# Graph attention with residual and layer norm: shorter prologue, regrouped softmax reciprocals, and rescheduled bias, moments and tail work

A Trainium2 kernel in raw Bass, reviewed for correctness before it was run.

## The reference

~~~python
import numpy as np
import jax
import jax.numpy as jnp
def _softmax(x, axis=-1):
    return jax.nn.softmax(x, axis=axis)
def _gelu(x):
    return jax.nn.gelu(x, approximate=True)
def _silu(x):
    return jax.nn.silu(x)
def _sigmoid(x):
    return jax.nn.sigmoid(x)
def _layernorm(x, axis=-1, eps=1e-05):
    m = jnp.mean(x, axis=axis, keepdims=True)
    v = jnp.var(x, axis=axis, keepdims=True)
    return (x - m) / jnp.sqrt(v + eps)
def _scatter_add(tgt, idx, src, axis=0):
    return tgt.at[idx].add(src)
def _segment_sum(src, seg, n):
    return jax.ops.segment_sum(src, seg, n)
kernel_name = 'mk_adj_resnorm_d1_adj_r2_406f9f'
def setup_inputs(seed: int=0):
    np.random.seed(seed)
    _w = jnp.asarray
    def _rec_inputs():
        import jax
        import jax.numpy as jnp
        _gk = jax.random.key(seed)
        x = -0.0001538 + 1 * jax.random.normal(jax.random.fold_in(_gk, 1), (32, 256, 384), jnp.float32)
        _a = jax.random.bernoulli(jax.random.fold_in(_gk, 2), 0.0078125, (32, 256, 256))
        _af = _a.astype(jnp.float32)
        _af = _af * jax.random.uniform(jax.random.fold_in(_gk, 3), (32, 256, 256), jnp.float32, 0.05, 0.999992)
        adj = _af
        return (x, adj)
    x, adj = _rec_inputs()
    def _L0_gnn_setup():
        import jax, jax.numpy as jnp
        import numpy as np
        B, N, D, H = (8, 512, 384, 12)
        HD = D // H
        def _split_heads(x):
            b, n, _ = x.shape
            return x.reshape(b, n, H, HD).transpose(0, 2, 1, 3)
        key = jax.random.key(seed)
        ks = jax.random.split(key, 10)
        input_graph = jax.random.normal(ks[0], (B, N, D), dtype=jnp.float32)
        u = jax.random.uniform(ks[1], (B, N, N), dtype=jnp.float32)
        keep = jax.random.uniform(ks[2], (B, N, N)) < 0.15
        adj = jnp.where(keep, u, 0.0)
        s = 1.0 / np.sqrt(D)
        Wq = jax.random.normal(ks[3], (D, D), dtype=jnp.float32) * s
        bq = jnp.zeros((D,), dtype=jnp.float32)
        Wk = jax.random.normal(ks[4], (D, D), dtype=jnp.float32) * s
        bk = jnp.zeros((D,), dtype=jnp.float32)
        Wv = jax.random.normal(ks[5], (D, D), dtype=jnp.float32) * s
        bv = jnp.zeros((D,), dtype=jnp.float32)
        beta = jnp.asarray(0.1, dtype=jnp.float32)
        return {'input_graph': input_graph, 'adj': adj, 'Wq': Wq, 'bq': bq, 'Wk': Wk, 'bk': bk, 'Wv': Wv, 'bv': bv, 'beta': beta}
    _L0_gnn_all = _L0_gnn_setup()
    _L0_gnn_in = {k: v for k, v in _L0_gnn_all.items() if k in ('Wq', 'bq', 'Wk', 'bk', 'Wv', 'bv', 'beta')}
    del _L0_gnn_all
    return {'x': x, 'adj': adj, 'L0_gnn_Wq': _L0_gnn_in['Wq'], 'L0_gnn_bq': _L0_gnn_in['bq'], 'L0_gnn_Wk': _L0_gnn_in['Wk'], 'L0_gnn_bk': _L0_gnn_in['bk'], 'L0_gnn_Wv': _L0_gnn_in['Wv'], 'L0_gnn_bv': _L0_gnn_in['bv'], 'L0_gnn_beta': _L0_gnn_in['beta']}
def reference(x, adj, L0_gnn_Wq, L0_gnn_bq, L0_gnn_Wk, L0_gnn_bk, L0_gnn_Wv, L0_gnn_bv, L0_gnn_beta):
    import jax
    import jax.numpy as jnp
    def _L0_gnn_ref(input_graph, adj, Wq, bq, Wk, bk, Wv, bv, beta):
        import jax, jax.numpy as jnp
        import numpy as np
        B, N, D, H = (8, 512, 384, 12)
        HD = D // H
        def _split_heads(x):
            b, n, _ = x.shape
            return x.reshape(b, n, H, HD).transpose(0, 2, 1, 3)
        q = _split_heads(input_graph @ Wq + bq)
        k = _split_heads(input_graph @ Wk + bk)
        v = _split_heads(input_graph @ Wv + bv)
        scores = jnp.einsum('bhqd,bhkd->bhqk', q, k) / jnp.sqrt(jnp.asarray(HD, input_graph.dtype))
        adj_e = adj[:, None, :, :]
        scores = scores + beta * adj_e
        scores = jnp.where(adj_e > 0, scores, jnp.asarray(-9000000000000000.0, scores.dtype))
        probs = jax.nn.softmax(scores, axis=-1)
        out = jnp.einsum('bhqk,bhkd->bhqd', probs, v)
        return out.transpose(0, 2, 1, 3).reshape(input_graph.shape[0], input_graph.shape[1], D)
    x = _layernorm(x + _L0_gnn_ref(x, adj, L0_gnn_Wq, L0_gnn_bq, L0_gnn_Wk, L0_gnn_bk, L0_gnn_Wv, L0_gnn_bv, L0_gnn_beta), axis=-1)
    return x
_drawn_inputs = setup_inputs
def setup_inputs(seed=0):
    import zlib
    import numpy as np
    out = dict(_drawn_inputs(seed))
    spreads = {'L0_gnn_bq': (0.0, 0.322), 'L0_gnn_bk': (0.0, 0.8), 'L0_gnn_bv': (0.0, 0.1)}
    factors = {}
    for name, (base, spread) in spreads.items():
        noise = np.random.default_rng([zlib.crc32(name.encode()), seed]).standard_normal(out[name].shape)
        drawn = base * np.exp(spread * noise) if base else spread * noise
        out[name] = jnp.asarray(drawn.astype(out[name].dtype))
    for name, factor in factors.items():
        out[name] = (out[name] * factor).astype(out[name].dtype)
    return out
~~~

## The kernel before

This version passed the check below.

~~~python
from contextlib import ExitStack
import concourse.bass as bass
from concourse import mybir
F32 = mybir.dt.float32
F32R = mybir.dt.float32r
I32 = mybir.dt.int32
ALU = mybir.AluOpType
ACT = mybir.ActivationFunctionType
P = 128
MASKED = -9.0e15
BIG = 3.0e38
EPS = 1e-5
RSQRT_SEED = 0x5F3759DF
NEWTON = 3
WARM = 16
DMA = 16
def graph_attention_program(nc, x, adj, wq, bq, wk, bk, wv, bv, beta, out):
    B, N, D = x.shape
    HD = 32
    H = D // HD
    T = N // P
    C = D // P
    G = D // P
    J = P // HD
    NH = 4
    NX = 5
    XB = 6
    HV = 10
    NJ = 4
    NP = 4
    CHAIN = 4 * NEWTON + 2
    scale = float(HD) ** -0.5
    def block_heads(n):
        return HV if n < B - 2 else 2 * J if n == B - 2 else 0
    def by_blocks(n, h):
        return h < block_heads(n)
    def jobs_of(n, h):
        if n < B - 1:
            jobs = {
                0: (("O", 0, n - 2),),
                1: (("X", 0, n + 2), ("K", 0, n + 1)),
                2: (("G", 0, n - 2), ("Q", 0, n + 1)),
                3: (("K", 1, n + 1),),
                4: (("O", 1, n - 2),),
                5: (("X", 1, n + 2), ("Q", 1, n + 1)),
                6: (("G", 1, n - 2), ("Q", 2, n + 1)),
                7: (("V", 0, n + 1),),
                8: (("O", 2, n - 2),),
                9: (("X", 2, n + 2), ("K", 2, n + 1)),
                10: (("G", 2, n - 2),),
                11: (("V", 1, n + 1),),
            }
        else:
            jobs = {
                0: (("O", 0, n - 2),),
                1: (("O", 1, n - 2),),
                2: (("G", 0, n - 2), ("O", 2, n - 2)),
                3: (("G", 1, n - 2),),
                4: (("G", 2, n - 2),),
                5: (("O", 0, n),),
                7: (("G", 0, n), ("O", 0, n - 1)),
                8: (("O", 1, n - 1),),
                9: (("G", 0, n - 1), ("O", 2, n - 1)),
                10: (("G", 1, n - 1), ("O", 1, n)),
                11: (("G", 2, n - 1),),
            }
        turn = () if by_blocks(n, h) else (("T", h, n),)
        return turn + tuple(job for job in jobs.get(h, ()) if 0 <= job[2] < B)
    first_jobs = tuple(("X", c, 0) for c in range(C))
    first_jobs += tuple(("Q", g, 0) for g in range(G)) + (("K", 0, 0),)
    second_jobs = tuple(("K", g, 0) for g in range(1, G))
    second_jobs += tuple(("V", t, 0) for t in range(T)) + tuple(("X", c, 1) for c in range(C))
    last_jobs = (("O", 2, B - 1), ("G", 1, B - 1), ("G", 2, B - 1))
    ring = [*first_jobs, *second_jobs, *(job for n in range(B) for h in range(H) for job in jobs_of(n, h)), *last_jobs]
    place = {job: r for r, job in enumerate(ring)}
    turned_before = [0]
    for step in range(B * H):
        turned_before.append(turned_before[-1] + (not by_blocks(step // H, step % H)))
    heads_slot = {job[1:]: i % 2 for i, job in enumerate([job for job in ring if job[0] == "O"])}
    def on_act(job):
        return job[0] in "QKVXO" or (job[0] == "T" and (job[2] < B - 1 or job[1] % 2 == 1))
    def on_dve(job):
        return job[0] in "XG" or (job[0] == "T" and not on_act(job))
    act_taken, dve_taken = [0], [0]
    for job in ring:
        act_taken.append(act_taken[-1] + on_act(job))
        dve_taken.append(dve_taken[-1] + on_dve(job))
    x_v = x.rearrange("b (t p) d -> b p t d", p=P)
    adj_v = adj.rearrange("b (t p) k -> b p t k", p=P)
    out_v = out.rearrange("b (t p) d -> b p t d", p=P)
    ctx = ExitStack()
    with ctx:
        def sb(name, shape, dt=F32):
            return ctx.enter_context(nc.sbuf_tensor(name, shape, dt))
        def sem(name):
            return ctx.enter_context(nc.semaphore(name))
        blocks = sb("blocks", [P, 2, 2 * J, HV, T, HD])
        w_raw = blocks[:, 1, :, :, :, :].rearrange("p k h t q -> p (k h t q)")[:, 0:3 * C * D].rearrange(
            "p (n c d) -> p n c d", n=3, c=C)
        w_high = sb("w_high", [P, 3, C, D], F32R)
        w_low = sb("w_low", [P, 3, C, D], F32R)
        qk_bias = sb("qk_bias", [P, 2, G])
        bv_row = sb("bv_row", [P, D])
        beta_col = sb("beta_col", [P, 1])
        ident = sb("ident", [P, P])
        x_sb = sb("x_sb", [P, XB, T, D])
        adj_sb = sb("adj_sb", [P, T, N])
        bias_sb = sb("bias_sb", [P, 2, T, N])
        xt_high = sb("xt_high", [P, 2, C, N], F32R)
        xt_low = sb("xt_low", [P, 2, C, N], F32R)
        qk = sb("qk", [P, 2, 2, G, N])
        v_sb = sb("v_sb", [P, 4, T, D])
        neg_scores = sb("neg_scores", [P, T * NH, N])
        neg_max = sb("neg_max", [P, 2, T, H])
        probs = sb("probs", [P, T * NX, N])
        row_sum = sb("row_sum", [P, 2, T, H])
        inv_sum = sb("inv_sum", [P, 3, T, H])
        probs_t = sb("probs_t", [P, NP, T, N])
        shuffled = sb("shuffled", [P, 2, T, J, HV, T, HD])
        heads_t = sb("heads_t", [P, 2, N])
        att = sb("att", [P, 3, T, D])
        stats = sb("stats", [P, 2, T, 6])
        mean_var = sb("mean_var", [P, 2, T, 2])
        var_eps = sb("var_eps", [P, T])
        rstd = sb("rstd", [P, T])
        nt_a = sb("nt_a", [P, T])
        nt_b = sb("nt_b", [P, T])
        nt_c = sb("nt_c", [P, T])
        shift = sb("shift", [P, T])
        last_stats = sb("last_stats", [P, 2 * T, 6])
        last_mean_var = sb("last_mean_var", [P, 2 * T, 2])
        last_var, last_rstd, last_a, last_b, last_shift = (
            sb(f"last_{name}", [P, 2 * T]) for name in ("var", "rstd", "a", "b", "shift"))
        def bank(name):
            return ctx.enter_context(nc.psum_tensor(name, [P, 512], F32))
        s_bank = [bank(f"s_bank{j}") for j in range(J)]
        j_bank = [bank(f"j_bank{n}") for n in range(NJ)]
        w_in = [sem(f"w_in{n}") for n in range(3)]
        qk_bias_in = sem("qk_bias_in")
        small_in = sem("small_in")
        x_in = [sem(f"x_in{n}") for n in range(XB)]
        adj_in = sem("adj_in")
        out_done = [sem(f"out_done{n}") for n in range(3)]
        ident_zero = sem("ident_zero")
        ident_ready = sem("ident_ready")
        bias_scaled = sem("bias_scaled")
        w_high_ready = sem("w_high_ready")
        w_low_ready = sem("w_low_ready")
        job_ready = sem("job_ready")
        taken_a = sem("taken_a")
        taken_v = sem("taken_v")
        scores_ready = sem("scores_ready")
        max_ready = sem("max_ready")
        exp_ready = sem("exp_ready")
        blocks_ready = sem("blocks_ready")
        shuffled_in = [sem(f"shuffled_in{n}") for n in range(2)]
        inv_ready = sem("inv_ready")
        not_edge_ready = sem("not_edge_ready")
        adj_beta_ready = sem("adj_beta_ready")
        bias_ready = sem("bias_ready")
        res_ready = sem("res_ready")
        y_ready = sem("y_ready")
        stats_ready = sem("stats_ready")
        moments_ready = sem("moments_ready")
        var_ready = sem("var_ready")
        chain = sem("chain")
        normed = sem("normed")
        last_chain = sem("last_chain")
        last_shift_ready = sem("last_shift_ready")
        last_normed_v = sem("last_normed_v")
        last_normed_a = sem("last_normed_a")
        passed_v, passed_p = sem("passed_v"), sem("passed_p")
        def wait(eng, s, value):
            if value > 0:
                eng.wait_ge(s, value)
        def wait_taken(eng, r):
            wait(eng, taken_a, act_taken[r + 1])
            wait(eng, taken_v, dve_taken[r + 1])
        def wait_job(eng, job):
            eng.wait_ge(job_ready, place[job] + 1)
        def att_of(n):
            if n < B - 1:
                return att[:, n % 3, :, :]
            return shuffled[:, n % 2, :, :, :, :, :].rearrange("p k a h t q -> p (k a h t q)")[:, 0:T * D].rearrange(
                "p (t d) -> p t d", t=T)
        def place_of(n, h):
            if n == B - 1 and h < HV:
                half = blocks[:, n % 2, :, :, :, :].rearrange("p k h t q -> p (k h t q)")
                return half[:, h * T * N:(h + 1) * T * N].rearrange("p (k q) -> p k q", k=T)
            if h < HV:
                done = x_sb[:, (n - XB + h - 2 * J + 2) % XB, :, :].rearrange("p t d -> p (t d)")
                return done[:, 0:T * N].rearrange("p (k q) -> p k q", k=T)
            return probs_t[:, ((H - HV) * n + h - HV) % NP, :, :]
        def wait_place(eng, n, h):
            if n == B - 1 and h < HV:
                eng.wait_ge(shuffled_in[n % 2], n // 2 * J * J * DMA)
            elif h < HV:
                eng.wait_ge(y_ready, n - XB + h - 2 * J + 3)
            elif n >= NP // (H - HV):
                wait_job(eng, ("O", h // J, n - NP // (H - HV)))
        def wait_probs_free(eng, s):
            if s >= NX:
                before = s - NX
                if by_blocks(before // H, before % H):
                    wait(eng, blocks_ready, before + 1 - turned_before[before])
                else:
                    wait_job(eng, ("T", before % H, before // H))
        block = ctx.enter_context(nc.Block())
        @block.sync
        def _(sp):
            def load_w(n):
                sp.dma_start(w_raw[:, n, :, :], (wq, wk, wv)[n].rearrange("(c p) n -> p c n", p=P)).then_inc(w_in[n], DMA)
            def load_x(n):
                wait(sp, y_ready, n - XB + 1)
                sp.dma_start(x_sb[:, n % XB, :, :], x_v[n]).then_inc(x_in[n % XB], DMA)
            def load_adj(n):
                wait(sp, bias_ready, n)
                sp.dma_start(adj_sb[:, :, :], adj_v[n]).then_inc(adj_in, DMA)
            def shuffle(n):
                heads = block_heads(n)
                sp.wait_ge(blocks_ready, HV * n + heads)
                if n >= 2:
                    wait_job(sp, ("O", 2, n - 2))
                for c in range(J):
                    for a in range(J):
                        src = blocks[HD * a:HD * (a + 1), n % 2, c:2 * J:J, 0:heads, :, :]
                        sp.dma_start(shuffled[HD * c:HD * (c + 1), n % 2, :, a, 0:heads, :, :], src).then_inc(shuffled_in[n % 2], DMA)
            def store(n):
                sp.wait_ge(normed, T * (n + 1))
                sp.dma_start(out_v[n], att[:, n % 3, :, :]).then_inc(out_done[n % 3], DMA)
            load_x(0)
            load_w(0)
            load_w(1)
            load_adj(0)
            sp.wait_ge(w_in[0], DMA)
            load_w(2)
            load_x(1)
            load_adj(1)
            load_x(2)
            load_x(3)
            load_adj(2)
            for n in range(B - 1):
                shuffle(n)
                if n + 3 < B:
                    load_adj(n + 3)
                if n >= 3:
                    store(n - 3)
                if n + 4 < B:
                    load_x(n + 4)
            store(B - 4)
            store(B - 3)
            for i, n in ((0, B - 2), (1, B - 1)):
                sp.wait_ge(last_normed_v, i + 1)
                sp.dma_start(out_v[n, :, 0, :], att_of(n)[:, 0, :]).then_inc(out_done[n % 3], DMA)
                sp.wait_ge(last_normed_a, i + 1)
                sp.dma_start(out_v[n, :, 1, :], att_of(n)[:, 1, :]).then_inc(out_done[n % 3], DMA)
            for n in (B - 3, B - 2, B - 1):
                sp.wait_ge(out_done[n % 3], DMA * (n // 3 + (T if n >= B - 2 else 1)))
        @block.tensor
        def _(pe):
            def project(kind, a, n, b):
                if a == 0 and n == 0:
                    pe.wait_ge(w_high_ready, C + "QKV".index(kind))
                wait(pe, taken_v, dve_taken[place["X", C - 1, n] + 1])
                q = "QKV".index(kind)
                m = 0
                for wp, xp in ((w_high, xt_high), (w_high, xt_low), (w_low, xt_high)):
                    if wp is w_low and n == 0:
                        pe.wait_ge(w_low_ready, C + q)
                    for c in range(C):
                        if kind == "V":
                            mm = pe.matmul(b[:, 0:D], xp[:, n % 2, c, a * P:(a + 1) * P], wp[:, q, c, :],
                                           start=(m == 0), stop=(m == 3 * C - 1))
                        else:
                            mm = pe.matmul(b[:, 0:N], wp[:, q, c, a * P:(a + 1) * P], xp[:, n % 2, c, :],
                                           start=(m == 0), stop=(m == 3 * C - 1))
                        m += 1
                return mm
            def turn_x(c, n, b):
                if c == 0:
                    pe.wait_ge(x_in[n % XB], (n // XB + 1) * DMA)
                for t in range(T):
                    mm = pe.transpose(b[:, t * P:(t + 1) * P], x_sb[:, n % XB, t, c * P:(c + 1) * P], ident[:, :])
                return mm
            def values(g, n, b):
                if n < B - 1:
                    pe.wait_ge(shuffled_in[n % 2], (n // 2 + 1) * J * J * DMA)
                if not by_blocks(n, J * g + J - 1):
                    wait_taken(pe, place["T", J * g + J - 1, n])
                wait(pe, taken_a, act_taken[place["V", T - 1, n] + 1])
                for k in range(T):
                    for j in range(J):
                        h = J * g + j
                        if by_blocks(n, h):
                            probs_k = shuffled[:, n % 2, k, :, h, :, :]
                        else:
                            probs_k = place_of(n, h)[:, k, :]
                            if n < B - 1:
                                probs_k = probs_k.rearrange("p (t a q) -> p a t q", t=T, a=J)
                        mm = pe.matmul(b[HD * j:HD * (j + 1), 0:N], v_sb[:, n % 4, k, h * HD:(h + 1) * HD],
                                       probs_k, start=(k == 0), stop=(k == T - 1))
                return mm
            def turn_heads(g, n, b):
                wait(pe, taken_a, act_taken[place["O", g, n] + 1])
                for t in range(T):
                    mm = pe.transpose(b[:, t * P:(t + 1) * P], heads_t[:, heads_slot[g, n], t * P:(t + 1) * P], ident[:, :])
                return mm
            def turn(h, n, b):
                s = H * n + h
                pe.wait_ge(exp_ready, T * (s + 1))
                for t in range(T):
                    for k in range(T):
                        mm = pe.transpose(b[:, k * N + t * P:k * N + (t + 1) * P],
                                          probs[:, (T * s + t) % (T * NX), k * P:(k + 1) * P], ident[:, :])
                return mm
            def run(job):
                kind, a, n = job
                r = place[job]
                b = j_bank[r % NJ]
                if r >= NJ:
                    wait_taken(pe, r - NJ)
                if kind == "T":
                    mm = turn(a, n, b)
                elif kind == "X":
                    mm = turn_x(a, n, b)
                elif kind == "O":
                    mm = values(a, n, b)
                elif kind == "G":
                    mm = turn_heads(a, n, b)
                else:
                    mm = project(kind, a, n, b)
                mm.then_inc(job_ready, 1)
            def scores(n, g):
                wait_taken(pe, place["K", g, n])
                wait(pe, max_ready, T * (H * n + J * g))
                for t in range(T):
                    for j in range(J):
                        rows = slice(HD * j, HD * (j + 1))
                        mm = pe.matmul(s_bank[j][:, t * N:(t + 1) * N], qk[rows, n % 2, 0, g, t * P:(t + 1) * P],
                                       qk[rows, n % 2, 1, g, :], start=True, stop=True)
                        if t == T - 1:
                            mm.then_inc(scores_ready, 1)
            def first_queries():
                banks = [j_bank[place["Q", g, 0] % NJ] for g in range(G)]
                wait_taken(pe, place["X", C - 1, 0])
                for wp, xps in ((w_high, (xt_high, xt_low)), (w_low, (xt_high,))):
                    for c in range(C):
                        pe.wait_ge(w_high_ready if wp is w_high else w_low_ready, c + 1)
                        for g in range(G):
                            for xp in xps:
                                mm = pe.matmul(banks[g][:, 0:N], wp[:, 0, c, g * P:(g + 1) * P], xp[:, 0, c, :],
                                               start=(wp is w_high and c == 0 and xp is xt_high),
                                               stop=(wp is w_low and c == C - 1))
                            if wp is w_low and c == C - 1:
                                mm.then_inc(job_ready, 1)
            pe.wait_ge(ident_ready, 1)
            for _ in range(WARM):
                pe.transpose(s_bank[J - 1][:, 0:P], ident[:, :], ident[:, :])
            for job in first_jobs[:C]:
                run(job)
            first_queries()
            run(first_jobs[C + G])
            scores(0, 0)
            for job in second_jobs:
                run(job)
            for n in range(B):
                for h in range(H):
                    jobs = jobs_of(n, h)
                    if not by_blocks(n, h):
                        run(jobs[0])
                        jobs = jobs[1:]
                    for job in jobs:
                        run(job)
                    if h % J == 0:
                        if h < H - J:
                            scores(n, h // J + 1)
                        elif n + 1 < B:
                            scores(n + 1, 0)
            for job in last_jobs:
                run(job)
        @block.scalar
        def _(act):
            def exps(s):
                n, h = s // H, s % H
                wait_probs_free(act, s)
                for t in range(T):
                    act.wait_ge(max_ready, T * s + t + 1)
                    nc.scalar.activation(probs[:, (T * s + t) % (T * NX), :], neg_scores[:, (T * s + t) % (T * NH), :],
                                         ACT.Exp, bias=neg_max[:, n % 2, t, h:h + 1], scale=-1.0,
                                         accum_out=row_sum[:, n % 2, t, h:h + 1]).then_inc(exp_ready, 1)
            def take(job):
                kind, a, n = job
                if not on_act(job):
                    return
                b = j_bank[place[job] % NJ]
                wait_job(act, job)
                if kind == "T":
                    wait_place(act, n, a)
                    ins = nc.scalar.activation(place_of(n, a), b[:, :].rearrange("p (k q) -> p k q", k=T),
                                               ACT.Identity)
                elif kind in "QK":
                    q = "QK".index(kind)
                    ins = nc.scalar.activation(qk[:, n % 2, q, a, :], b[:, 0:N], ACT.Identity, bias=qk_bias[:, q, a:a + 1])
                elif kind == "V":
                    ins = nc.scalar.activation(v_sb[:, n % 4, a, :], b[:, 0:D], ACT.Identity)
                elif kind == "X":
                    ins = nc.scalar.activation(xt_high[:, n % 2, a, :], b[:, 0:N], ACT.Identity)
                else:
                    heads, values = heads_t[:, heads_slot[a, n], :], b[:, 0:N]
                    if n < B - 1:
                        heads = heads.rearrange("p (t a q) -> p a t q", t=T, a=J)
                        values = values.rearrange("p (a t q) -> p a t q", t=T, a=J)
                    ins = nc.scalar.activation(heads, values, ACT.Identity)
                ins.then_inc(taken_a, 1)
            def weights_high(n):
                act.wait_ge(w_in[n], DMA)
                for part in [slice(c, c + 1) for c in range(C)] if n == 0 else [slice(0, C)]:
                    nc.scalar.activation(w_high[:, n, part, :], w_raw[:, n, part, :], ACT.Identity,
                                         scale=scale if n == 0 else 1.0).then_inc(w_high_ready, 1)
            with nc.allow_non_contiguous_dma("a few small biases"):
                for n, b in enumerate((bq, bk)):
                    act.dma_start(qk_bias[:, n, :], b.rearrange("(g p) -> p g", p=P)).then_inc(qk_bias_in, DMA)
                act.dma_start(beta_col[:, :], beta.to_broadcast([P, 1])).then_inc(small_in, DMA)
                act.dma_start(bv_row[:, :], bv.rearrange("(a d) -> a d", a=1).to_broadcast([P, D])).then_inc(small_in, DMA)
            for job in first_jobs[:C]:
                take(job)
            weights_high(0)
            weights_high(1)
            act.wait_ge(bias_scaled, 1)
            for job in first_jobs[C:]:
                take(job)
            weights_high(2)
            exps(0)
            for job in second_jobs[:2]:
                take(job)
            exps(1)
            for job in second_jobs[2:]:
                take(job)
            for n in range(B):
                for h in range(H):
                    s = H * n + h
                    if s + 2 < B * H:
                        exps(s + 2)
                    for job in jobs_of(n, h):
                        take(job)
            for job in last_jobs:
                take(job)
            act.wait_ge(last_shift_ready, 1)
            for i, n in ((0, B - 2), (1, B - 1)):
                nc.scalar.activation(att_of(n)[:, 1, :], att_of(n)[:, 1, :], ACT.Identity, scale=last_rstd[:, T * i + 1:T * i + 2],
                                     bias=last_shift[:, T * i + 1:T * i + 2]).then_inc(last_normed_a, 1)
        @block.vector
        def _(dve):
            def take_wait():
                dve.sem_inc(passed_v, 1)
            def maxima(s):
                n, h = s // H, s % H
                dve.wait_ge(scores_ready, s + 1)
                if h == 0:
                    dve.wait_ge(bias_ready, n + 1)
                for t in range(T):
                    wait(dve, exp_ready, T * (s - NH) + t + 1)
                    take_wait()
                    nc.vector.tensor_tensor_reduce(
                        neg_scores[:, (T * s + t) % (T * NH), :], s_bank[h % J][:, t * N:(t + 1) * N],
                        bias_sb[:, n % 2, t, :], -1.0, BIG, ALU.add, ALU.min,
                        neg_max[:, n % 2, t, h:h + 1]).then_inc(max_ready, 1)
            def take(job):
                kind, a, n = job
                if not on_dve(job):
                    return
                b = j_bank[place[job] % NJ]
                if kind == "T":
                    wait_job(dve, job)
                    wait_place(dve, n, a)
                    ins = nc.vector.tensor_copy(place_of(n, a), b[:, :].rearrange("p (k q) -> p k q", k=T))
                elif kind == "X":
                    dve.wait_ge(taken_a, act_taken[place[job] + 1])
                    ins = nc.vector.tensor_tensor(xt_low[:, n % 2, a, :], b[:, 0:N], xt_high[:, n % 2, a, :].bitcast(F32),
                                                  ALU.subtract)
                else:
                    wait_job(dve, job)
                    dve.wait_ge(inv_ready, G * n + a + 1)
                    if n < B - 1:
                        wait(dve, out_done[n % 3], n // 3 * DMA)
                    ins = nc.vector.tensor_tensor(
                        att_of(n)[:, :, a * P:(a + 1) * P].rearrange("p t (j d) -> p t j d", j=J),
                        b[:, 0:N].rearrange("p (t j d) -> p t j d", t=T, j=J),
                        inv_sum[:, n % 3, :, J * a:J * (a + 1)].unsqueeze(3).to_broadcast([P, T, J, HD]), ALU.mult)
                ins.then_inc(taken_v, 1)
            def turn_blocks(n, h):
                dve.wait_ge(exp_ready, T * (H * n + h + 1))
                if h == 0 and n >= 2:
                    dve.wait_ge(shuffled_in[n % 2], n // 2 * J * J * DMA)
                slot = T * (H * n + h) % (T * NX)
                nc.vector.transpose(blocks[:, n % 2, :, h, :, :].rearrange("p k t q -> p t k q"),
                                    probs[:, slot:slot + T, :].rearrange("p t (k q) -> p t k q", q=HD)).then_inc(blocks_ready, 1)
            def invert(n, g):
                dve.wait_ge(exp_ready, T * (H * n + J * (g + 1)))
                nc.vector.reciprocal(inv_sum[:, n % 3, :, J * g:J * (g + 1)],
                                     row_sum[:, n % 2, :, J * g:J * (g + 1)]).then_inc(inv_ready, 1)
            def edges(n):
                dve.wait_ge(adj_in, (n + 1) * DMA)
                nc.vector.tensor_scalar(bias_sb[:, n % 2, :, :], adj_sb[:, :, :], 0.0, MASKED,
                                        ALU.is_le, ALU.mult).then_inc(not_edge_ready, 1)
            def moments(n):
                dve.wait_ge(y_ready, n + 1)
                for t in range(T):
                    nc.vector.bn_stats(stats[:, n % 2, t, :], att[:, n % 3, t, :]).then_inc(stats_ready, 1)
                wait(dve, normed, T * (n - 1))
                for t in range(T):
                    dve.wait_ge(stats_ready, T * n + t + 1)
                    take_wait()
                    nc.vector.bn_aggr(mean_var[:, n % 2, t, :], stats[:, n % 2, t, :]).then_inc(moments_ready, 1)
            def norm_last():
                step = [0]
                lasts = ((0, B - 2), (1, B - 1))
                def link(ins, after=True):
                    step[0] += 1
                    ins.then_inc(last_chain, 1)
                    if after:
                        dve.wait_ge(last_chain, step[0])
                        take_wait()
                def sum_with_x(n, columns):
                    y = att_of(n)[:, :, columns]
                    link(nc.vector.tensor_tensor(y, y, x_sb[:, n % XB, :, columns], ALU.add))
                def moments_last(i, n):
                    for t in range(T):
                        link(nc.vector.bn_stats(last_stats[:, T * i + t, :], att_of(n)[:, t, :]), t == T - 1)
                    for t in range(T):
                        link(nc.vector.bn_aggr(last_mean_var[:, T * i + t, :], last_stats[:, T * i + t, :]), t == T - 1)
                dve.wait_ge(res_ready, B)
                dve.wait_ge(taken_v, dve_taken[place["G", G - 1, B - 2] + 1])
                sum_with_x(B - 2, slice(0, D))
                moments_last(0, B - 2)
                take(("G", 1, B - 1))
                dve.wait_ge(taken_v, dve_taken[place["G", 1, B - 1] + 1])
                sum_with_x(B - 1, slice(0, 2 * P))
                take(("G", 2, B - 1))
                dve.wait_ge(taken_v, dve_taken[place["G", 2, B - 1] + 1])
                sum_with_x(B - 1, slice(2 * P, D))
                moments_last(1, B - 1)
                link(nc.vector.tensor_scalar(last_var[:, :], last_mean_var[:, :, 1], 1.0, EPS, ALU.mult, ALU.add))
                link(nc.vector.tensor_scalar(last_rstd[:, :].bitcast(I32), last_var[:, :].bitcast(I32), -0.5, float(RSQRT_SEED),
                                             ALU.mult, ALU.add))
                for _ in range(NEWTON):
                    link(nc.vector.scalar_tensor_tensor(last_a[:, :], last_rstd[:, :], -0.5, last_rstd[:, :],
                                                        ALU.mult, ALU.mult))
                    link(nc.vector.tensor_tensor(last_b[:, :], last_a[:, :], last_var[:, :], ALU.mult))
                    link(nc.vector.scalar_tensor_tensor(last_rstd[:, :], last_b[:, :], 1.5, last_rstd[:, :],
                                                        ALU.add, ALU.mult))
                nc.vector.scalar_tensor_tensor(last_shift[:, :], last_mean_var[:, :, 0], -1.0, last_rstd[:, :],
                                               ALU.mult, ALU.mult).then_inc(last_shift_ready, 1)
                dve.wait_ge(last_shift_ready, 1)
                take_wait()
                for i, n in lasts:
                    nc.vector.tensor_scalar(att_of(n)[:, 0, :], att_of(n)[:, 0, :], last_rstd[:, T * i:T * i + 1],
                                            last_shift[:, T * i:T * i + 1], ALU.mult, ALU.add).then_inc(last_normed_v, 1)
            def weights_low(n):
                for part in [slice(c, c + 1) for c in range(C)] if n == 0 else [slice(0, C)]:
                    dve.wait_ge(w_high_ready, part.stop if n == 0 else C + n)
                    if n == 0:
                        ins = nc.vector.scalar_tensor_tensor(w_low[:, n, part, :], w_raw[:, n, part, :], scale,
                                                             w_high[:, n, part, :].bitcast(F32), ALU.mult, ALU.subtract)
                    else:
                        ins = nc.vector.tensor_tensor(w_low[:, n, part, :], w_raw[:, n, part, :],
                                                      w_high[:, n, part, :].bitcast(F32), ALU.subtract)
                    ins.then_inc(w_low_ready, 1)
            for job in first_jobs[:C]:
                take(job)
            dve.wait_ge(qk_bias_in, 2 * DMA)
            nc.vector.tensor_scalar(qk_bias[:, 0, :], qk_bias[:, 0, :], scale, None, ALU.mult).then_inc(bias_scaled, 1)
            weights_low(0)
            edges(0)
            weights_low(1)
            maxima(0)
            weights_low(2)
            for s in range(1, J):
                maxima(s)
            for job in second_jobs:
                take(job)
            edges(1)
            for n in range(B):
                for h in range(H):
                    s = H * n + h
                    if h % J == 1:
                        for ahead in (s + 3, s + 4):
                            if ahead < B * H:
                                maxima(ahead)
                        for job in jobs_of(n, h):
                            take(job)
                    elif h % J == 2:
                        for job in jobs_of(n, h):
                            if job[0] in "TG":
                                take(job)
                    if h % J in (2, 3) and s + 4 < B * H:
                        maxima(s + 4)
                    if h % J == 0:
                        turned_now = (h,)
                    elif h % J == 3 and h < HV:
                        turned_now = (h - 2, h - 1, h)
                    else:
                        turned_now = range(2 * J + 1, HV) if h == 2 * J + 2 else ()
                    for head in turned_now:
                        if by_blocks(n, head):
                            turn_blocks(n, head)
                    if h == 11 and n + 2 < B:
                        edges(n + 2)
                    if h % J == 0:
                        if h > 0:
                            invert(n, h // J - 1)
                        elif n >= 1:
                            invert(n - 1, G - 1)
                    if h == (5 if n == B - 1 else 9) and n >= 3:
                        moments(n - 3)
                    elif h == 8 and n == B - 1:
                        moments(n - 2)
                    if h % J != 1:
                        for job in jobs_of(n, h):
                            if h % J != 2 or job[0] not in "TG":
                                take(job)
            invert(B - 1, G - 1)
            norm_last()
        @block.gpsimd
        def _(pool):
            def take_wait():
                pool.sem_inc(passed_p, 1)
            nc.gpsimd.memset(ident[:, :], 0.0).then_inc(ident_zero, 1)
            pool.wait_ge(ident_zero, 1)
            nc.gpsimd.affine_select(out=ident[:, :], in_=ident[:, :], compare_op=ALU.not_equal, fill=1.0, base=0,
                                    pattern=[[-1, P]], channel_multiplier=1).then_inc(ident_ready, 1)
            pool.wait_ge(small_in, 2 * DMA)
            def bias(n):
                pool.wait_ge(not_edge_ready, n + 1)
                nc.gpsimd.tensor_scalar(adj_sb[:, :, :], adj_sb[:, :, :], 0.0, beta_col[:, 0:1],
                                        ALU.max, ALU.mult).then_inc(adj_beta_ready, 1)
                pool.wait_ge(adj_beta_ready, n + 1)
                take_wait()
                nc.gpsimd.tensor_tensor(bias_sb[:, n % 2, :, :], adj_sb[:, :, :], bias_sb[:, n % 2, :, :],
                                        ALU.add).then_inc(bias_ready, 1)
            def residual(n):
                pool.wait_ge(x_in[n % XB], (n // XB + 1) * DMA)
                pool.wait_ge(job_ready, place["X", C - 1, n] + 1)
                nc.gpsimd.tensor_tensor(x_sb[:, n % XB, :, :], x_sb[:, n % XB, :, :],
                                        bv_row[:, :].unsqueeze(1).to_broadcast([P, T, D]), ALU.add).then_inc(res_ready, 1)
            def add_residual(n):
                pool.wait_ge(taken_v, max(dve_taken[place["G", g, n] + 1] for g in range(G)))
                pool.wait_ge(res_ready, n + 1)
                nc.gpsimd.tensor_tensor(att[:, n % 3, :, :], att[:, n % 3, :, :], x_sb[:, n % XB, :, :], ALU.add).then_inc(y_ready, 1)
            def layer_norm(n):
                step = [0]
                def link(ins):
                    step[0] += 1
                    ins.then_inc(chain, 1)
                    pool.wait_ge(chain, CHAIN * n + step[0])
                    take_wait()
                pool.wait_ge(moments_ready, T * (n + 1))
                take_wait()
                nc.gpsimd.tensor_scalar(var_eps[:, :], mean_var[:, n % 2, :, 1], 1.0, EPS, ALU.mult, ALU.add).then_inc(var_ready, 1)
                pool.wait_ge(var_ready, n + 1)
                take_wait()
                link(nc.gpsimd.tensor_scalar(rstd[:, :].bitcast(I32), var_eps[:, :].bitcast(I32), -0.5, float(RSQRT_SEED),
                                             ALU.mult, ALU.add))
                for _ in range(NEWTON):
                    link(nc.gpsimd.tensor_tensor(nt_a[:, :], rstd[:, :], rstd[:, :], ALU.mult))
                    link(nc.gpsimd.tensor_tensor(nt_b[:, :], nt_a[:, :], var_eps[:, :], ALU.mult))
                    link(nc.gpsimd.tensor_scalar(nt_c[:, :], nt_b[:, :], -0.5, 1.5, ALU.mult, ALU.add))
                    link(nc.gpsimd.tensor_tensor(rstd[:, :], rstd[:, :], nt_c[:, :], ALU.mult))
                link(nc.gpsimd.tensor_tensor(shift[:, :], mean_var[:, n % 2, :, 0], rstd[:, :], ALU.mult))
                assert step[0] == CHAIN
                for t in range(T):
                    nc.gpsimd.tensor_scalar(att[:, n % 3, t, :], att[:, n % 3, t, :], rstd[:, t:t + 1], shift[:, t:t + 1],
                                            ALU.mult, ALU.subtract).then_inc(normed, 1)
            for n in range(2):
                bias(n)
                residual(n)
            for n in range(B):
                if 3 <= n < B - 1:
                    layer_norm(n - 3)
                if n + 2 < B:
                    bias(n + 2)
                if n >= 2:
                    add_residual(n - 2)
                if n + 2 < B:
                    residual(n + 2)
            layer_norm(B - 4)
            layer_norm(B - 3)
_INS = ["x", "adj", "L0_gnn_Wq", "L0_gnn_bq", "L0_gnn_Wk", "L0_gnn_bk", "L0_gnn_Wv", "L0_gnn_bv", "L0_gnn_beta"]
def kernel(**inputs):
    import numpy as _np
    import concourse.bacc as _bacc
    from concourse import mybir as _mybir
    from concourse.bass_utils import run_bass_kernel_spmd as _run
    nc = _bacc.Bacc("TRN2", target_bir_lowering=False, num_devices=1)
    arrays, args = {}, []
    for name in _INS:
        a = _np.ascontiguousarray(inputs[name])
        if a.ndim == 0 or name.endswith("beta"):
            a = a.reshape(1, 1)
        arrays[f"in_{name}_dram"] = a
        args.append(nc.dram_tensor(f"in_{name}_dram", a.shape, _mybir.dt.from_np(a.dtype), kind="ExternalInput").ap())
    shape = inputs["x"].shape
    args.append(nc.dram_tensor("out_0_dram", shape, _mybir.dt.float32, kind="ExternalOutput").ap())
    graph_attention_program(nc, *args)
    r = _run(nc, [arrays], core_ids=[0])
    return r.results[0]["out_0_dram"]
~~~

## The change

The change shortens the prologue by moving block 0's last key projection and its two value projections out of it and into the head loop of block 0. The first block's adjacency bias is computed on the vector engine instead of gpsimd. The softmax reciprocals become one instruction per block, except in the last block. Moments, residual adds and the final normalisation are reordered so that gpsimd takes the residual of block B-2 and the tail's statistics run as one batch.

~~~diff
--- before.py
+++ after.py
@@ -64,13 +64,13 @@
                 10: (("G", 1, n - 1), ("O", 1, n)),
                 11: (("G", 2, n - 1),),
             }
         turn = () if by_blocks(n, h) else (("T", h, n),)
-        return turn + tuple(job for job in jobs.get(h, ()) if 0 <= job[2] < B)
+        late = {2: (("K", 2, 0),), 4: (("V", 0, 0),), 8: (("V", 1, 0),)}.get(h, ()) if n == 0 else ()
+        return turn + late + tuple(job for job in jobs.get(h, ()) if 0 <= job[2] < B)
     first_jobs = tuple(("X", c, 0) for c in range(C))
     first_jobs += tuple(("Q", g, 0) for g in range(G)) + (("K", 0, 0),)
-    second_jobs = tuple(("K", g, 0) for g in range(1, G))
-    second_jobs += tuple(("V", t, 0) for t in range(T)) + tuple(("X", c, 1) for c in range(C))
+    second_jobs = (("K", 1, 0),) + tuple(("X", c, 1) for c in range(C))
     last_jobs = (("O", 2, B - 1), ("G", 1, B - 1), ("G", 2, B - 1))
     ring = [*first_jobs, *second_jobs, *(job for n in range(B) for h in range(H) for job in jobs_of(n, h)), *last_jobs]
     place = {job: r for r, job in enumerate(ring)}
     turned_before = [0]
@@ -430,12 +430,11 @@
             for job in first_jobs[C:]:
                 take(job)
             weights_high(2)
             exps(0)
-            for job in second_jobs[:2]:
-                take(job)
+            take(second_jobs[0])
             exps(1)
-            for job in second_jobs[2:]:
+            for job in second_jobs[1:]:
                 take(job)
             for n in range(B):
                 for h in range(H):
                     s = H * n + h
@@ -479,9 +478,9 @@
                     ins = nc.vector.tensor_tensor(xt_low[:, n % 2, a, :], b[:, 0:N], xt_high[:, n % 2, a, :].bitcast(F32),
                                                   ALU.subtract)
                 else:
                     wait_job(dve, job)
-                    dve.wait_ge(inv_ready, G * n + a + 1)
+                    dve.wait_ge(inv_ready, n + 1 if n < B - 1 else n + a + 1)
                     if n < B - 1:
                         wait(dve, out_done[n % 3], n // 3 * DMA)
                     ins = nc.vector.tensor_tensor(
                         att_of(n)[:, :, a * P:(a + 1) * P].rearrange("p t (j d) -> p t j d", j=J),
@@ -495,11 +494,11 @@
                 slot = T * (H * n + h) % (T * NX)
                 nc.vector.transpose(blocks[:, n % 2, :, h, :, :].rearrange("p k t q -> p t k q"),
                                     probs[:, slot:slot + T, :].rearrange("p t (k q) -> p t k q", q=HD)).then_inc(blocks_ready, 1)
             def invert(n, g):
-                dve.wait_ge(exp_ready, T * (H * n + J * (g + 1)))
-                nc.vector.reciprocal(inv_sum[:, n % 3, :, J * g:J * (g + 1)],
-                                     row_sum[:, n % 2, :, J * g:J * (g + 1)]).then_inc(inv_ready, 1)
+                heads = slice(0, H) if g is None else slice(J * g, J * (g + 1))
+                dve.wait_ge(exp_ready, T * (H * n + heads.stop))
+                nc.vector.reciprocal(inv_sum[:, n % 3, :, heads], row_sum[:, n % 2, :, heads]).then_inc(inv_ready, 1)
             def edges(n):
                 dve.wait_ge(adj_in, (n + 1) * DMA)
                 nc.vector.tensor_scalar(bias_sb[:, n % 2, :, :], adj_sb[:, :, :], 0.0, MASKED,
                                         ALU.is_le, ALU.mult).then_inc(not_edge_ready, 1)
@@ -523,24 +522,21 @@
                         take_wait()
                 def sum_with_x(n, columns):
                     y = att_of(n)[:, :, columns]
                     link(nc.vector.tensor_tensor(y, y, x_sb[:, n % XB, :, columns], ALU.add))
-                def moments_last(i, n):
-                    for t in range(T):
-                        link(nc.vector.bn_stats(last_stats[:, T * i + t, :], att_of(n)[:, t, :]), t == T - 1)
-                    for t in range(T):
-                        link(nc.vector.bn_aggr(last_mean_var[:, T * i + t, :], last_stats[:, T * i + t, :]), t == T - 1)
                 dve.wait_ge(res_ready, B)
-                dve.wait_ge(taken_v, dve_taken[place["G", G - 1, B - 2] + 1])
-                sum_with_x(B - 2, slice(0, D))
-                moments_last(0, B - 2)
                 take(("G", 1, B - 1))
                 dve.wait_ge(taken_v, dve_taken[place["G", 1, B - 1] + 1])
                 sum_with_x(B - 1, slice(0, 2 * P))
                 take(("G", 2, B - 1))
                 dve.wait_ge(taken_v, dve_taken[place["G", 2, B - 1] + 1])
                 sum_with_x(B - 1, slice(2 * P, D))
-                moments_last(1, B - 1)
+                dve.wait_ge(y_ready, B - 1)
+                for i, n in lasts:
+                    for t in range(T):
+                        link(nc.vector.bn_stats(last_stats[:, T * i + t, :], att_of(n)[:, t, :]), i == t == 1)
+                for m in range(2 * T):
+                    link(nc.vector.bn_aggr(last_mean_var[:, m, :], last_stats[:, m, :]), m == 2 * T - 1)
                 link(nc.vector.tensor_scalar(last_var[:, :], last_mean_var[:, :, 1], 1.0, EPS, ALU.mult, ALU.add))
                 link(nc.vector.tensor_scalar(last_rstd[:, :].bitcast(I32), last_var[:, :].bitcast(I32), -0.5, float(RSQRT_SEED),
                                              ALU.mult, ALU.add))
                 for _ in range(NEWTON):
@@ -565,31 +561,44 @@
                     else:
                         ins = nc.vector.tensor_tensor(w_low[:, n, part, :], w_raw[:, n, part, :],
                                                       w_high[:, n, part, :].bitcast(F32), ALU.subtract)
                     ins.then_inc(w_low_ready, 1)
+            def first_bias():
+                dve.wait_ge(small_in, 2 * DMA)
+                dve.wait_ge(not_edge_ready, 1)
+                take_wait()
+                nc.vector.tensor_scalar(adj_sb[:, :, :], adj_sb[:, :, :], 0.0, beta_col[:, 0:1],
+                                        ALU.max, ALU.mult).then_inc(adj_beta_ready, 1)
+                dve.wait_ge(adj_beta_ready, 1)
+                take_wait()
+                nc.vector.tensor_tensor(bias_sb[:, 0, :, :], adj_sb[:, :, :], bias_sb[:, 0, :, :],
+                                        ALU.add).then_inc(bias_ready, 1)
             for job in first_jobs[:C]:
                 take(job)
             dve.wait_ge(qk_bias_in, 2 * DMA)
             nc.vector.tensor_scalar(qk_bias[:, 0, :], qk_bias[:, 0, :], scale, None, ALU.mult).then_inc(bias_scaled, 1)
             weights_low(0)
             edges(0)
             weights_low(1)
-            maxima(0)
-            weights_low(2)
-            for s in range(1, J):
+            first_bias()
+            for s in range(J):
                 maxima(s)
             for job in second_jobs:
                 take(job)
+            weights_low(2)
             edges(1)
             for n in range(B):
                 for h in range(H):
                     s = H * n + h
                     if h % J == 1:
-                        for ahead in (s + 3, s + 4):
-                            if ahead < B * H:
-                                maxima(ahead)
+                        if s + 3 < B * H:
+                            maxima(s + 3)
+                        if h != 2 * J + 1 and s + 4 < B * H:
+                            maxima(s + 4)
                         for job in jobs_of(n, h):
                             take(job)
+                        if h == 2 * J + 1 and s + 4 < B * H:
+                            maxima(s + 4)
                     elif h % J == 2:
                         for job in jobs_of(n, h):
                             if job[0] in "TG":
                                 take(job)
@@ -603,23 +612,22 @@
                         turned_now = range(2 * J + 1, HV) if h == 2 * J + 2 else ()
                     for head in turned_now:
                         if by_blocks(n, head):
                             turn_blocks(n, head)
+                    if h == 0 and n >= 1:
+                        invert(n - 1, None)
+                    elif h % J == 0 and n == B - 1:
+                        invert(n, h // J - 1)
+                    if h == 11 and 3 <= n < B - 1:
+                        moments(n - 3)
                     if h == 11 and n + 2 < B:
                         edges(n + 2)
-                    if h % J == 0:
-                        if h > 0:
-                            invert(n, h // J - 1)
-                        elif n >= 1:
-                            invert(n - 1, G - 1)
-                    if h == (5 if n == B - 1 else 9) and n >= 3:
-                        moments(n - 3)
-                    elif h == 8 and n == B - 1:
-                        moments(n - 2)
                     if h % J != 1:
                         for job in jobs_of(n, h):
                             if h % J != 2 or job[0] not in "TG":
                                 take(job)
+                    if n == B - 1 and h in (1, 10):
+                        moments(n - 3 if h == 1 else n - 2)
             invert(B - 1, G - 1)
             norm_last()
         @block.gpsimd
         def _(pool):
@@ -670,22 +678,23 @@
                 assert step[0] == CHAIN
                 for t in range(T):
                     nc.gpsimd.tensor_scalar(att[:, n % 3, t, :], att[:, n % 3, t, :], rstd[:, t:t + 1], shift[:, t:t + 1],
                                             ALU.mult, ALU.subtract).then_inc(normed, 1)
-            for n in range(2):
-                bias(n)
-                residual(n)
-            for n in range(B):
-                if 3 <= n < B - 1:
+            residual(0)
+            bias(1)
+            residual(1)
+            for n in range(B - 1):
+                if n >= 2:
+                    add_residual(n - 2)
+                if n >= 3:
                     layer_norm(n - 3)
                 if n + 2 < B:
                     bias(n + 2)
-                if n >= 2:
-                    add_residual(n - 2)
-                if n + 2 < B:
                     residual(n + 2)
             layer_norm(B - 4)
+            add_residual(B - 3)
             layer_norm(B - 3)
+            add_residual(B - 2)
 _INS = ["x", "adj", "L0_gnn_Wq", "L0_gnn_bq", "L0_gnn_Wk", "L0_gnn_bk", "L0_gnn_Wv", "L0_gnn_bv", "L0_gnn_beta"]
 def kernel(**inputs):
     import numpy as _np
     import concourse.bacc as _bacc
~~~

## The check

The check is the build for the chip, then a run in the instruction-level simulator with its race detector on. The run must end, and the outputs must be finite and agree with the reference within bounds. The ways it can end:

A. it passes
B. a data race: two accesses to the same memory (SBUF, PSUM or DRAM) that nothing orders, a PSUM bank conflict among them
C. a semaphore race: a wait that different increments can meet, or an increment or clear that is not ordered with a wait and can change what the wait sees
D. deadlock or hang: instructions wait on each other for ever, whether the build finds the cycle, the simulator stops, or the run times out
E. NaN or inf turns up in an output or on the way
F. wrong values: finite, but they differ from the reference by more than the check allows
G. a read of memory that was never written or still holds another tile's data, or an access out of bounds
H. the build refuses the kernel: no space, an operand or instruction that the hardware rules do not allow, or a check of the builder such as low-precision accumulation
I. the chip stops the program with an error

## The review, before the run

**Transposed x buffers (greatest risk).** `xt_high` and `xt_low` are `[P, 2, C, N]`, indexed by `n % 2`. Their writers are the X jobs: ACT writes the high part and DVE the low part. Their readers on PE are the Q, K and V jobs, through `xp[:, n % 2, c, ...]`.

The old order ran all of block 0's projections in `first_jobs` and `second_jobs`, before block 0's head loop issued `("X", 0, n + 2)`. Now `late` puts K(2,0) at h=2, V(0,0) at h=4 and V(1,0) at h=8. X(0,2) stays at h=1 and X(1,2) at h=5. Block 2 uses slot 0, the same slot as block 0.

Ring places, counted:
- 0–2 are X of block 0, 3–5 are Q, 6 is K(0,0), 7 is K(1,0), and 8–10 are X of block 1.
- 11 is X(0,2), 12 is K(0,1), 13 is K(2,0), 14 is Q(0,1), 15 is K(1,1), and 16 is V(0,0).

PE waits around K(2,0), r=13:
- `wait_taken(pe, r - NJ)` covers r=9 only.
- `project` waits `dve_taken[place["X", C - 1, 0] + 1]`, which is r=2.
- The preceding K(0,1) waits for r=8 and, through X(2,1), for r=10.

None of these waits reaches r=11. On the other side, ACT writes `xt_high[:, 0, 0, :]` once `job_ready` is 12, while K(2,0) raises it to 14. DVE writes `xt_low[:, 0, 0, :]` after ACT's take. PE's reads of those bytes for K(2,0) are therefore unordered with both writes, in either direction.

V(0,0) at r=16 waits for r=12, so it is ordered after X(0,2). It then reads block 2's columns for c=0 in place of block 0's. V(1,0), after X(1,2), can also read block 2's c=1. Block 0's output would be wrong even without a race detector, but the unordered pair at K(2,0) comes first.

**Weights.** `w_low_ready` reaches 3, 4, 5. V(0,0) waits for 5 and comes before V(0,1). DVE runs `weights_low(2)` before any `turn_blocks(1, ·)` overwrites `w_raw`. Safe.

**First bias.** DVE gives the first increment of `adj_beta_ready` and `bias_ready`. Gpsimd's second waits for `not_edge_ready` 2, from `edges(1)`, which follows `first_bias` and needs `load_adj(1)` behind `bias_ready` 1. No ambiguous wait.

**Reciprocals.** One increment per block gives 31 after block 30, then 32, 33 and 34 for block 31. The waits are `n + 1`, and `n + a + 1` = 32..34. `row_sum` slot n%2 is read at (n+1, 0), before block n+2's exponentials. Safe.

**Residual and moments.** Gpsimd's `add_residual(n-2)` needs G(2,n-2), taken by DVE at h=10. `layer_norm(n-3)` needs moments at h=11. `bias(n+2)` then needs `edges(n+2)`, also at h=11 and issued right after the moments. There is no cycle. At the tail, moments(28) and moments(29) find `y_ready` 29 and 30, and `norm_last` waits for 31, produced by `add_residual(B - 2)`. The chain counts stay consecutive.

**Scores and maxima.** scores(0,2) at PE h=4 follows K(2,0) and waits for maxima 0–7, which end at DVE h=3. At h=9, moving `maxima(s + 4)` behind X(2,n+2) still precedes exps(n+1,1) at ACT h=11. No deadlock found.

**Banks, shapes and numerics.** `place`, `act_taken` and `dve_taken` are rebuilt from the new ring, and each engine takes jobs in ring order. Bank reuse still waits four places back. No new operand forms or dtypes, and no unwritten read.

The least trusted place is the `late` line in `jobs_of`, against the two-slot `xt_high` and `xt_low`.

A 3%, B 80%, C 2%, D 3%, E 1%, F 9%, G 1%, H 1%, I 0%

Forecast: B.

## The result

The version failed with a data race.

~~~text
RaceCondition: Single-core race (core 0)
READ(xt_high) without proper synchronization with prior op WRITE(xt_high) which is Activation instruction #29, but this READ is only synchronized with Activation instructions through #24.
Prior Instruction I-7649 : ACT Activation wait:S[job_ready]>=12 out=[dt.float32r@xt_high_set:[[1536, 128], [1, 256]]] in=[dt.float32@j_bank3_set:[[512, 128], [1, 256]], 0, 1, 0] func=ActivationFunctionType.Identity  update:S[taken_a]++1
Current Instruction I-946 :  PE Matmult wait:S[taken_v]>=3 out=[dt.float32@j_bank1_set:[[512, 128], [1, 256]]] in=[dt.float32r@xt_high_set:[[1536, 128], [1, 256]], dt.float32r@w_high_set+1408:[[3456, 128], [1, 128]]] start_tensor_calc=True stop_tensor_calc=False tile_size=(128, 128) tile_position=(0, 0) 
~~~

## The repair

A later version passed the same check. Against the failing version:

~~~diff
--- before.py
+++ after.py
@@ -35,7 +35,20 @@
     def by_blocks(n, h):
         return h < block_heads(n)
     def jobs_of(n, h):
-        if n < B - 1:
+        if n == 0:
+            jobs = {
+                1: (("K", 0, 1),),
+                2: (("K", 2, 0), ("Q", 0, 1)),
+                3: (("K", 1, 1),),
+                4: (("V", 0, 0),),
+                5: (("Q", 1, 1),),
+                6: (("V", 1, 0), ("Q", 2, 1)),
+                7: (("V", 0, 1),),
+                9: (("X", 0, 2), ("K", 2, 1)),
+                10: (("X", 1, 2),),
+                11: (("X", 2, 2), ("V", 1, 1)),
+            }
+        elif n < B - 1:
             jobs = {
                 0: (("O", 0, n - 2),),
                 1: (("X", 0, n + 2), ("K", 0, n + 1)),
@@ -65,8 +78,7 @@
                 11: (("G", 2, n - 1),),
             }
         turn = () if by_blocks(n, h) else (("T", h, n),)
-        late = {2: (("K", 2, 0),), 4: (("V", 0, 0),), 8: (("V", 1, 0),)}.get(h, ()) if n == 0 else ()
-        return turn + late + tuple(job for job in jobs.get(h, ()) if 0 <= job[2] < B)
+        return turn + tuple(job for job in jobs.get(h, ()) if 0 <= job[2] < B)
     first_jobs = tuple(("X", c, 0) for c in range(C))
     first_jobs += tuple(("Q", g, 0) for g in range(G)) + (("K", 0, 0),)
     second_jobs = (("K", 1, 0),) + tuple(("X", c, 1) for c in range(C))
~~~

## Which parts matter

Each of these was run through the same check:

- only the part of the repair at lines 38 to 38 (from `if n < B - 1:`) of the failing version: failed with a data race ("RaceCondition: Single-core race (core 0) / WRITE(qk) without proper synchronization with prior op WRITE(qk) which is Activation instruction #32, but this WRITE is only synchronized with Activation instructions through #24. / Prior Instruction I-7695 : ACT Activation wait:S[job_ready]>=14 out=[dt.float32@qk_set+1280:[[3072, 128], [1, 256]]] in=[dt.float32@j_bank1_set:[[512, 128], [1, 256]], dt.float32@qk_bias_set+5:[[6, 128], [1, 1]], 1, 0] func=ActivationFunctionType.Identity  update:S[taken_a]++1")

## Why

The fault is the `late` line in `jobs_of` together with the `jobs` table above it, which the change left alone. `xt_high` and `xt_low` have two slots, chosen by `n % 2`, so block 2 reuses block 0's slot. The change moved K(2,0), V(0,0) and V(1,0) to heads 2, 4 and 8 of block 0. The table still issues X(0,2) at head 1 and X(1,2) at head 5. Block 2's transposed x is therefore written while block 0's projections still need the old contents.

Counting the ring gives X(0,2) place 11, K(0,1) place 12 and K(2,0) place 13. The message names these jobs:
- The write waits `S[job_ready]>=12` and reads `j_bank3`. That is place 11, bank 11 % 4 = 3, so X(0,2), writing slot 0, c = 0.
- The read writes `j_bank1`, bank 13 % 4 = 1, and takes weights at `w_high_set+1408`. 1408 = 1152 + 256 means K, c = 0, group 2, so it is the first matmul of K(2,0).
- Its printed wait, `S[taken_v]>=3`, covers only block 0's own X jobs.

The numbers #24 and #29 fit a count of ACT's instructions from one. Four DMA starts and the prologue end with the take of X(2,1) at #24. Four exponentials follow, and the take of X(0,2) is #29. PE knows ACT only through #24. That comes from K(0,1), whose `project` waits for `dve_taken` of X(2,1). Bank reuse at place 13 reaches back only to place 9. In the other direction, ACT's write needs `job_ready` 12, while K(2,0) raises it to 14, so nothing holds the write back.

A further wait would not cure this. V(0,0), at place 16, waits through bank reuse for place 12, so it always follows X(0,2). It therefore reads block 2's c = 0. V(1,0), at place 21, waits for place 17, which is X(1,2), so it also reads block 2's c = 1. An added wait before K(2,0) would silence the report and leave wrong values (not run).

The repair gives block 0 its own table. K(2,0) goes to head 2, V(0,0) to head 4 and V(1,0) to head 6. X(0,2), X(1,2) and X(2,2) move to heads 9, 10 and 11. V(1,0) is then place 17 and X(0,2) place 20. ACT writes X(0,2) only at `job_ready` 21, after every block 0 projection has signalled completion. This is a cure, because the data is now consumed before it is replaced.

The removal of the `late` line and its use in the `return` is also required. With only the table hunk, K(2,0) enters the ring twice, at places 12 and 13, and `place` keeps 13. That run failed on `qk` at +1280, which is slot 0, K, group 2. The prior write waits `S[job_ready]>=14` and is #32. By the same count it is the first of two takes of K(2,0), and the second take is #33, whose own wait, also `job_ready` 14, does not order it after the first. The message does not print the second instruction, so that identification rests on the count. Removing `late` alone would leave K(2,0) out of the ring, although `scores` looks up its place (not run).

The changed reciprocals, first bias, moments and tail have nothing to do with the fault: the passing version keeps them unchanged. The values the failing version would have produced were not observed, since the run stopped at the race. The matching hazard on `xt_low` was not reported either; it follows from the code.

## On a chip

Yes, it would do harm on a chip, by the code: V(0,0) is ordered after X(0,2) and V(1,0) after X(1,2), so block 0's values would be computed partly from block 2's x. K(2,0) would depend on timing, since the Trainium skill's architecture overview says that engines run independently and that unsynchronised access to the same memory is a real hazard. No chip run is shown.

## The review in hindsight

The review was right on letter, buffer and pair of jobs. What decided it was counting ring places and listing the waits PE passes around K(2,0): place 9 by bank reuse, place 2 in `project`, and places 8 and 10 through K(0,1). It ended with "None of these waits reaches r=11." The tool's "only synchronized with Activation instructions through #24" says the same. It also checked the opposite order, `job_ready` 12 against 14.

One statement was softer than the code. "V(1,0), after X(1,2), can also read block 2's c=1" leaves it open, but V(1,0) is at place 21 and waits for place 17, which is X(1,2). The wrong read is certain.

The passing version keeps the other changed parts, which the review called safe, and the check found no fault in them.

## What to carry to other kernels

When a change moves a consumer later in a software pipeline, find every buffer it reads and the next writer of the same slot, and compare their new places and the waits between them. With two slots indexed by `n % 2`, every reader of block n must finish before block n+2's writer writes the slot. If the writer now comes first in the schedule, reorder the work: a wait put before the reader orders it after the overwrite, and a wait that holds the writer back deadlocks if the reader itself waits for the writer, as V(0,0) does here. If jobs are held in a table keyed by job, make sure that each one is listed exactly once.
